# A change to a kernel

A Trainium2 kernel in Tile for eight cores. Each change is traced through the code before it is run; then its result is given, and at the end why.

## The inputs

From the reference program:

~~~python
kernel_name = 'mk_conv_seq_d1_conv_nchw512_372756'
_drawn_inputs = setup_float32
def setup_float32(seed: int = 0):
    np.random.seed(seed)
    _w = jnp.asarray
    def _rec_inputs():
        import jax
        import jax.numpy as jnp
        _gk = jax.random.key(0)
        x = 7.22e-05 + 1 * jax.random.normal(jax.random.fold_in(_gk, 1), (16, 512, 32, 32), jnp.float32)
        return x
    x = _rec_inputs()
    def _L0_conv_setup():
        import jax, jax.numpy as jnp
        import numpy as np
        NUM_GROUPS = 32
        EPS = 1e-06
        NUM_HEADS = 8
        def group_norm32(x, gamma, beta):
            b, c, h, w = x.shape
            xf = x.astype(jnp.float32).reshape(b, NUM_GROUPS, -1)
            mean = xf.mean(axis=-1, keepdims=True)
            var = xf.var(axis=-1, keepdims=True)
            xn = ((xf - mean) * jax.lax.rsqrt(var + EPS)).reshape(b, c, h, w)
            xn = xn * gamma[None, :, None, None] + beta[None, :, None, None]
            return xn.astype(x.dtype)
        key = jax.random.key(0)
        ks = jax.random.split(key, 4)
        b, c, h, w = (16, 512, 32, 32)
        x = jax.random.normal(ks[0], (b, c, h, w), dtype=jnp.float32)
        w_qkv = jax.random.normal(ks[1], (3 * c, c), dtype=jnp.float32) * (1.0 / np.sqrt(c))
        b_qkv = jnp.zeros((3 * c,), dtype=jnp.float32)
        w_proj = jax.random.normal(ks[2], (c, c), dtype=jnp.float32) * (1.0 / np.sqrt(c))
        b_proj = jnp.zeros((c,), dtype=jnp.float32)
        gamma = jnp.ones((c,), dtype=jnp.float32)
        beta = jnp.zeros((c,), dtype=jnp.float32)
        return {'x': x, 'w_qkv': w_qkv, 'b_qkv': b_qkv, 'w_proj': w_proj, 'b_proj': b_proj, 'gamma': gamma, 'beta': beta}
    _L0_conv_all = _L0_conv_setup()
    _L0_conv_in = {k: v for k, v in _L0_conv_all.items() if k in ('w_qkv', 'b_qkv', 'w_proj', 'b_proj', 'gamma', 'beta', )}
    del _L0_conv_all
    return {
        "x": x,
        "L0_conv_w_qkv": _L0_conv_in["w_qkv"],
        "L0_conv_b_qkv": _L0_conv_in["b_qkv"],
        "L0_conv_w_proj": _L0_conv_in["w_proj"],
        "L0_conv_b_proj": _L0_conv_in["b_proj"],
        "L0_conv_gamma": _L0_conv_in["gamma"],
        "L0_conv_beta": _L0_conv_in["beta"],
    }
def setup_float32(seed=0):
    import zlib
    import numpy as np
    out = dict(_drawn_inputs(seed))
    spreads = {'L0_conv_b_qkv': (0.0, 0.1),
     'L0_conv_b_proj': (0.0, 0.1),
     'L0_conv_gamma': (1.0, 0.2),
     'L0_conv_beta': (0.0, 0.1)}
    factors = {}
    for name, (base, spread) in spreads.items():
        noise = np.random.default_rng([zlib.crc32(name.encode()), seed]).standard_normal(out[name].shape)
        drawn = base * np.exp(spread * noise) if base else spread * noise
        out[name] = jnp.asarray(drawn.astype(out[name].dtype))
    for name, factor in factors.items():
        out[name] = (out[name] * factor).astype(out[name].dtype)
    return out
def setup_inputs():
    return {k: jnp.asarray(v).astype(jnp.bfloat16) for k, v in setup_float32(0).items()}
~~~

## The kernel

This version passes the check below.

~~~python
import concourse.bass as bass
import concourse.tile as tile
from concourse import mybir
from concourse.masks import make_identity
from concourse.libnrt import PhysicalAddress
from concourse.kernels.custom_comms.operand import get_peer_info
BF = mybir.dt.bfloat16
F32 = mybir.dt.float32
ACT = mybir.ActivationFunctionType
OP = mybir.AluOpType
ET = mybir.EngineType
L2P = {PhysicalAddress.from_phys(p).to_logical(): PhysicalAddress.from_phys(p) for p in range(128)}
NB = 2
NT = 4
HW = 1024
SCALE = 0.125
CYC = 3
RZ_LO = 1e-30
RZ_HI = 1e30
EPS = 1e-6
SLICES = {0: [(0, 512), (512, 512)], 1: [(0, 512), (512, 256), (768, 256)]}
def input_shard_spec():
    return {"x": (("core_a", "core_b", "hbm"), None, None, None)}
class Step:
    __slots__ = ("b", "si", "n0", "ns", "pair", "ms", "unit")
class Unit:
    __slots__ = ("b", "si", "n0", "ns", "pair", "steps", "idx", "ptiles")
def build_units():
    units = []
    for b in range(NB):
        combos = []
        for si, (n0, ns) in enumerate(SLICES[b]):
            for pair in range(4):
                combos.append((si, n0, ns, pair))
        for si, n0, ns, pair in combos:
            u = Unit()
            u.b, u.si, u.n0, u.ns, u.pair, u.idx = b, si, n0, ns, pair, len(units)
            u.steps = []
            u.ptiles = {}
            units.append(u)
    steps = []
    for u in units:
        per = 512 // u.ns
        for m0 in range(0, 8, per):
            s = Step()
            s.b, s.si, s.n0, s.ns, s.pair, s.unit = u.b, u.si, u.n0, u.ns, u.pair, u
            s.ms = list(range(m0, m0 + per))
            u.steps.append(len(steps))
            steps.append(s)
    return units, steps
def kernel(tc, ins, outs):
    nc = tc.nc
    out = outs[0]
    x, wqkv, bqkv = ins["x"], ins["L0_conv_w_qkv"], ins["L0_conv_b_qkv"]
    wproj, bproj = ins["L0_conv_w_proj"], ins["L0_conv_b_proj"]
    gamma, beta = ins["L0_conv_gamma"], ins["L0_conv_beta"]
    units, steps = build_units()
    pieces = [(b, si, n0, ns) for b in range(NB) for si, (n0, ns) in enumerate(SLICES[b])]
    LAST = pieces[-1][:2]
    parts = [(p[0], p[1], p[3], c0, c1) for p in pieces for c0, c1 in ([(0, 2), (2, 4)] if p[0] == 1 else [(0, 4)])]
    NEAR = [(1, 2, 3), (4, 5, 6, 7)]
    land = {}
    for b, si, ns, c0, c1 in parts:
        for g in range(2):
            land[b, si, c0, g] = nc.dram_tensor(f"land_{b}_{si}_{c0}_{g}", [len(NEAR[g]), (c1 - c0) * 128, ns], BF)
    redo = [nc.dram_tensor(f"redo_{b}", [8, 512, HW], BF) for b in range(NB)]
    from contextlib import ExitStack
    with ExitStack() as st:
        def pool(name, bufs=1, **kw):
            return st.enter_context(tc.tile_pool(name=name, bufs=bufs, **kw))
        const = pool("const")
        psS = pool("psS", 3, space=bass.MemoryType.PSUM)
        psM = pool("psM", 2, space=bass.MemoryType.PSUM)
        ppool = pool("ppool", 34)
        work = pool("work", 2)
        opool = pool("opool", 3)
        xs = [const.tile([128, NT, HW], BF, name=f"x{b}") for b in range(NB)]
        xn = [const.tile([128, NT, HW], BF, name=f"xn{b}") for b in range(NB)]
        wT = const.tile([128, NT, 1536], BF, name="wT")
        wpT = const.tile([128, NT, 512], BF, name="wpT")
        qk = [[const.tile([128, 2, HW], BF, name=f"qk{b}_{p}") for p in range(4)] for b in range(NB)]
        vv = [[const.tile([128, 8, 65], BF, name=f"v{b}_{m}") for m in range(8)] for b in range(NB)]
        ident = const.tile([128, 128], BF, name="ident")
        gmat = const.tile([128, 128], F32, name="gmat")
        par = const.tile([24, 128], BF, name="par")
        parT = const.tile([128, 24], F32, name="parT")
        bvb = const.tile([128, 512], BF, name="bvb")
        rzall = const.tile([128, 128], F32, name="rzall")
        def xsrc(b, t):
            return x[b, t * 128:(t + 1) * 128].rearrange("p h w -> p (h w)")
        for t in range(NT):
            nc.sync.dma_start(out=xs[0][:, t], in_=xsrc(0, t))
        nc.gpsimd.dma_start(out=par[0:4], in_=gamma.rearrange("(t p) -> t p", p=128))
        nc.gpsimd.dma_start(out=par[4:8], in_=beta.rearrange("(t p) -> t p", p=128))
        nc.gpsimd.dma_start(out=par[8:12], in_=bproj.rearrange("(t p) -> t p", p=128))
        nc.gpsimd.dma_start(out=par[12:24], in_=bqkv.rearrange("(t p) -> t p", p=128))
        for k in range(NT):
            nc.sync.dma_start(out=wT[:, k, 0:1024], in_=wqkv[0:1024, k * 128:(k + 1) * 128], transpose=True)
        for k in range(NT):
            nc.sync.dma_start(out=wT[:, k, 1024:1536], in_=wqkv[1024:1536, k * 128:(k + 1) * 128], transpose=True)
        for k in range(NT):
            nc.sync.dma_start(out=wpT[:, k, :], in_=wproj[:, k * 128:(k + 1) * 128], transpose=True)
        nc.sync.dma_start(out=bvb[:], in_=bqkv[1024:1536].rearrange("(a n) -> a n", a=1).to_broadcast([128, 512]))
        nc.sync.dma_start(out=xs[1][:], in_=x[1].rearrange("(t p) h w -> p t (h w)", p=128))
        st.enter_context(tc.manual_schedule(engines={ET.PE, ET.DVE, ET.Activation, ET.Pool}))
        make_identity(nc, ident[:])
        nc.gpsimd.memset(gmat[:], 1.0 / 16)
        nc.gpsimd.affine_select(out=gmat[:].rearrange("p (g j) -> p g j", j=16), in_=gmat[:].rearrange("p (g j) -> p g j", j=16),
                                pattern=[[-16, 8], [0, 16]], compare_op=OP.is_ge, fill=0.0, base=0, channel_multiplier=1)
        nc.gpsimd.affine_select(out=gmat[:].rearrange("p (g j) -> p g j", j=16), in_=gmat[:].rearrange("p (g j) -> p g j", j=16),
                                pattern=[[16, 8], [0, 16]], compare_op=OP.is_ge, fill=0.0, base=15, channel_multiplier=-1)
        for b in range(NB):
            for m in range(8):
                nc.gpsimd.memset(vv[b][m][:, :, 64:65], 1.0)
        def mm_tile(shape, dtype, name):
            return psM.tile(shape, dtype, name=name, tag="mm")
        wm = const.tile([128, 512], BF, name="wm")
        nc.vector.memset(wm[:], 0.0)
        epst = const.tile([128, 1], F32, name="epst")
        nc.vector.memset(epst[:], EPS)
        sq = const.tile([128, 1], F32, name="sq")
        nc.scalar.activation(sq[:], epst[:], ACT.Sqrt)
        def warm(n):
            wps = mm_tile([128, 512], F32, "wps")
            for i in range(n):
                nc.tensor.matmul(wps[:], wm[:, 0:128], wm[:], start=True, stop=True)
        warm(24)
        ptp = mm_tile([128, 24], BF, "ptp")
        nc.tensor.transpose(ptp[:], par[:], ident[0:24, 0:24])
        gT, bT, bpT, bqT = parT[:, 0:4], parT[:, 4:8], parT[:, 8:12], parT[:, 12:24]
        st2s = [const.tile([128, NT + 1, 2], F32, name=f"st2_{b}") for b in range(NB)]
        abt = [const.tile([128, 2, NT], F32, name=f"ab{b}") for b in range(NB)]
        def stat_tiles(b, halves):
            bss = {}
            for t, hs in halves:
                bss[t] = work.tile([128, 2, 6], F32, name=f"bs{t}")
                for h in hs:
                    nc.vector.bn_stats(bss[t][:, h], xs[b][:, t, h * 512:(h + 1) * 512])
            for t, hs in halves:
                nc.vector.bn_aggr(st2s[b][:, t], bss[t][:, 0:len(hs)].rearrange("p a f -> p (a f)"))
            for t, hs in halves:
                mt = st2s[b][:, t, 0:1]
                nc.vector.scalar_tensor_tensor(st2s[b][:, t, 1:2], mt, mt, st2s[b][:, t, 1:2], op0=OP.mult, op1=OP.add)
                if len(hs) == 1:
                    nc.vector.tensor_scalar(st2s[b][:, t], st2s[b][:, t], 0.5, None, op0=OP.mult)
        def stat_act(b, t, col, lo):
            junk = work.tile([128, HW], BF, name="junk")
            src = xs[b][:, t, lo:HW]
            nc.scalar.activation(junk[:, lo:HW], src, ACT.Identity, scale=1.0 / HW, accum_out=st2s[b][:, col, 0:1])
            nc.scalar.activation(junk[:, lo:HW], src, ACT.Square, scale=1.0 / 32, accum_out=st2s[b][:, col, 1:2])
        def stat_fin(b):
            st2 = st2s[b]
            gp = mm_tile([128, NT, 2], F32, "gp")
            nc.tensor.matmul(gp[:].rearrange("p t k -> p (t k)"), gmat[:], st2[:, 0:NT].rearrange("p t k -> p (t k)"), start=True, stop=(b == 1))
            if b == 0:
                nc.tensor.matmul(gp[:, NT - 1], gmat[:], st2[:, NT], start=False, stop=True)
            gs = work.tile([128, NT, 2], F32, name="gs")
            nc.vector.tensor_copy(gs[:], gp[:])
            var = work.tile([128, NT], F32, name="var")
            nc.vector.tensor_tensor(var[:], gs[:, :, 0], gs[:, :, 0], op=OP.mult)
            nc.vector.tensor_tensor(var[:], gs[:, :, 1], var[:], op=OP.subtract)
            rstd = work.tile([128, NT], F32, name="rstd")
            if b == 0:
                nc.vector.tensor_scalar(var[:], var[:], 0.0, None, op0=OP.max)
                nc.scalar.activation(rstd[:], var[:], ACT.Sqrt, bias=epst[:])
                nc.vector.reciprocal(rstd[:], rstd[:])
            else:
                nc.vector.tensor_scalar(var[:], var[:], 0.0, EPS, op0=OP.max, op1=OP.add)
                ri = rstd[:].bitcast(mybir.dt.int32)
                nc.vector.tensor_scalar(ri, var[:].bitcast(mybir.dt.int32), 1, None, op0=OP.logical_shift_right)
                nc.vector.tensor_scalar(ri, ri, -1, 0x5F3759DF, op0=OP.mult, op1=OP.add)
                tmp = work.tile([128, NT], F32, name="tmp")
                for _ in range(3):
                    nc.gpsimd.tensor_tensor(tmp[:], rstd[:], rstd[:], op=OP.mult)
                    nc.gpsimd.tensor_tensor(tmp[:], tmp[:], var[:], op=OP.mult)
                    nc.gpsimd.tensor_scalar(tmp[:], tmp[:], -0.5, 1.5, op0=OP.mult, op1=OP.add)
                    nc.gpsimd.tensor_tensor(rstd[:], rstd[:], tmp[:], op=OP.mult)
            a, bb = abt[b][:, 0], abt[b][:, 1]
            eng = nc.vector if b == 0 else nc.gpsimd
            eng.tensor_tensor(a, rstd[:], gT, op=OP.mult)
            eng.tensor_tensor(bb, gs[:, :, 0], a, op=OP.mult)
            eng.tensor_tensor(bb, bT, bb, op=OP.subtract)
        def xnorm(b, t):
            a, bb = abt[b][:, 0], abt[b][:, 1]
            if b == 0 and t == 1:
                nc.scalar.activation(xn[b][:, t], xs[b][:, t], ACT.Identity, bias=bb[:, t:t + 1], scale=a[:, t:t + 1])
            elif b == 0:
                nc.vector.tensor_scalar(xn[b][:, t], xs[b][:, t], a[:, t:t + 1], bb[:, t:t + 1], op0=OP.mult, op1=OP.add)
            else:
                nc.gpsimd.tensor_scalar(xn[b][:, t], xs[b][:, t], a[:, t:t + 1], bb[:, t:t + 1], op0=OP.mult, op1=OP.add)
        stat_act(0, 1, 1, 0)
        stat_act(0, 3, 4, 512)
        stat_tiles(0, [(0, (0, 1)), (2, (0, 1)), (3, (0,))])
        nc.vector.tensor_copy(parT[:], ptp[:])
        stat_fin(0)
        warm(9)
        for t in (0, 2, 3, 1):
            xnorm(0, t)
        KORD = (0, 2, 3, 1)
        def f_qk(b, pair, which, half):
            def go():
                ps = mm_tile([128, 512], F32, "qkps")
                ot = which * 4 + pair
                for k in KORD:
                    nc.tensor.matmul(ps[:], wT[:, k, ot * 128:(ot + 1) * 128], xn[b][:, k, half * 512:(half + 1) * 512],
                                     start=(k == KORD[0]), stop=(k == KORD[-1]))
                nc.vector.tensor_scalar(qk[b][pair][:, which, half * 512:(half + 1) * 512], ps[:], bqT[:, ot:ot + 1], None, op0=OP.add)
            return go
        def f_v(b, m):
            def go():
                ps = mm_tile([128, 512], F32, "vps")
                for k in range(NT):
                    nc.tensor.matmul(ps[:], xn[b][:, k, m * 128:(m + 1) * 128], wT[:, k, 1024:1536],
                                     start=(k == 0), stop=(k == NT - 1))
                nc.vector.tensor_tensor(vv[b][m][:, :, 0:64], ps[:].rearrange("p (h d) -> p h d", d=64),
                                        bvb[:].rearrange("p (h d) -> p h d", d=64), op=OP.add)
            return go
        o_tiles = {}
        oT_tiles = {}
        avs = {}
        zoff = [0]
        def f_av(u, es):
            nt = u.ns // 128
            ne = len(es)
            def go():
                av = mm_tile([128, 512], F32, "av")
                for q, e in enumerate(es):
                    for j in range(nt):
                        c = (q * nt + j) * 65
                        for m in range(8):
                            pt, off = u.ptiles[m]
                            nc.tensor.matmul(av[:, c:c + 65], pt[:, e, off + j * 128: off + (j + 1) * 128],
                                             vv[u.b][m][:, u.pair * 2 + e, :], start=(m == 0), stop=(m == 7))
                z0 = zoff[0]
                zoff[0] += ne * nt
                if es[0] == 0:
                    o_tiles[u.idx] = opool.tile([128, nt, 128], BF, name="o", tag="o")
                rz = rzall[:, z0:z0 + ne * nt].rearrange("p (e n a) -> p e n a", e=ne, a=1)
                avv = av[:, 0:ne * nt * 65].rearrange("p (e n d) -> p e n d", e=ne, d=65)
                nc.vector.reciprocal(rz, avv[:, :, :, 64:65])
                ov = o_tiles[u.idx][:, :, es[0] * 64:(es[-1] + 1) * 64].rearrange("p n (e d) -> p e n d", e=ne)
                nc.vector.tensor_tensor(ov, avv[:, :, :, 0:64], rz.to_broadcast([128, ne, nt, 64]), op=OP.mult)
            return go
        def f_tr(u):
            nt = u.ns // 128
            def go():
                key = (u.b, u.si)
                if key not in oT_tiles:
                    oT_tiles[key] = opool.tile([128, 4, u.ns], BF, name=f"oT{u.ns}", tag="oT")
                tp = mm_tile([128, u.ns], BF, "trps")
                for j in range(nt):
                    nc.tensor.transpose(tp[:, j * 128:(j + 1) * 128], o_tiles[u.idx][:, j], ident[:])
                nc.vector.tensor_copy(oT_tiles[key][:, u.pair], tp[:])
            return go
        y_tiles = {}
        def f_proj(b, si, n0, ns, ct):
            def go():
                key = (b, si)
                if ct == 0:
                    y_tiles[key] = opool.tile([128, NT, ns], BF, name=f"y{ns}", tag="y")
                ps = mm_tile([128, ns], F32, "pjps")
                for k in range(NT):
                    nc.tensor.matmul(ps[:], wpT[:, k, ct * 128:(ct + 1) * 128], oT_tiles[key][:, k], start=(k == 0), stop=(k == NT - 1))
                nc.vector.scalar_tensor_tensor(y_tiles[key][:, ct], ps[:], bpT[:, ct:ct + 1], xs[b][:, ct, n0:n0 + ns], op0=OP.add, op1=OP.add)
                if ct == NT - 1:
                    send(b, si, n0, ns, 2 * b, NT)
                elif b == 1 and ct == 1:
                    send(b, si, n0, ns, 0, 2)
            return go
        part_no = {(b, si, c0): i for i, (b, si, _, c0, _) in enumerate(parts)}
        flags = const.tile([1, 8, 16], F32, name="flags")
        cc = st.enter_context(tc.collective(replica_groups=[list(range(8))], shared_outs=[l[:] for l in land.values()] + [r[:] for r in redo] + [flags[:]],
                                            sems=2 * len(parts) + 1 + NB))
        first = [True]
        outr = out.rearrange("(q b) c h w -> b q c (h w)", b=NB)
        outv = out.rearrange("(q b) (t p) h w -> b p q t (h w)", b=NB, p=128)
        def send(b, si, n0, ns, c0, c1):
            recv = [cc.sems[2 * part_no[b, si, c0] + g] for g in range(2)]
            y = y_tiles[b, si]
            ld = [land[b, si, c0, g] for g in range(2)]
            for arm in tc.SwitchCoreId(engines=[ET.Pool, ET.SP], n=128):
                r = arm.logical % 8
                base = arm.logical - r
                if r != 0:
                    pi = get_peer_info(arm.pa, L2P[base])
                    g = 0 if r in NEAR[0] else 1
                    cc.remote_dma(ld[g][NEAR[g].index(r)].rearrange("(t p) n -> p t n", p=128), y[:, c0:c1], remote_sem=recv[g], pid=pi.peer_pid,
                                  routing_id=pi.peer_routing_id, dma_engine_mask=pi.peer_dma_mask)
                else:
                    if first[0]:
                        cc.wait_entry_barrier(synchronizes=[])
                    nc.sync.dma_start(out=outv[b][:, 0, c0:c1, n0:n0 + ns], in_=y[:, c0:c1])
                    for g in range(2):
                        tot = sum(bin(get_peer_info(L2P[base + q], arm.pa).peer_dma_mask).count("1") for q in NEAR[g])
                        cc.wait_inc(recv[g], tot, acquire=[ld[g][:]])
                        nc.sync.dma_start(out=outr[b][NEAR[g][0]:NEAR[g][-1] + 1, c0 * 128:c1 * 128, n0:n0 + ns], in_=ld[g][:])
            first[0] = False
        pre = []
        def last_pre(cts):
            b, si, n0, ns = pieces[-1]
            if LAST not in y_tiles:
                y_tiles[LAST] = opool.tile([128, NT, ns], BF, name="ylast", tag="y")
            for ct in cts:
                ps2 = mm_tile([128, 2, 256], F32, "pl") if ct == 2 else psS.tile([128, 2, 512], F32, name="pl", tag="s")
                pre.append(ps2[:, 0, 0:ns])
                nc.tensor.matmul(pre[ct], ident[:], xs[b][:, ct, n0:n0 + ns], start=True, stop=False)
                for k in range(3):
                    nc.tensor.matmul(pre[ct], wpT[:, k, ct * 128:(ct + 1) * 128], oT_tiles[LAST][:, k], start=False, stop=False)
        def last_fin():
            b, si, n0, ns = pieces[-1]
            y = y_tiles[LAST]
            for ct in range(NT):
                nc.tensor.matmul(pre[ct], wpT[:, 3, ct * 128:(ct + 1) * 128], oT_tiles[LAST][:, 3], start=False, stop=True)
                if ct % 2:
                    nc.scalar.activation(y[:, ct], pre[ct], ACT.Identity, bias=bpT[:, ct:ct + 1])
                    send(b, si, n0, ns, ct - 1, ct + 1)
                else:
                    nc.vector.tensor_scalar(y[:, ct], pre[ct], bpT[:, ct:ct + 1], None, op0=OP.add)
        MM = 0.263
        fill = []
        avq = []
        other = {}
        nsteps = len(steps)
        first_unit = {}
        for u in units:
            first_unit.setdefault((u.b, u.pair), u.steps[0])
        bstart = {0: 0, 1: min(u.steps[0] for u in units if u.b == 1)}
        vdone = [0, 0]
        def add(rel, dl, cost, fn, vb=None):
            fill.append([rel, dl, len(fill), cost, fn, vb])
        B1REL = 30
        half1 = {}
        for u in units:
            if u.n0 >= 512:
                half1.setdefault((u.b, u.pair), u.steps[0])
        for b in range(NB):
            for pair in range(4):
                st0 = first_unit[b, pair]
                for half in range(2):
                    for which in (1, 0):
                        if b == 0 and pair == 0 and half == 0:
                            continue
                        dl = half1[b, pair] - 3 if (half == 1 and which == 0) else st0 + 4 * half - 3
                        add(0 if b == 0 else B1REL, dl, 4 * MM, f_qk(b, pair, which, half))
            for m in range(8):
                add(0 if b == 0 else B1REL, bstart[b] + 10 + m, 4 * MM, f_v(b, m), b)
        lastu = {}
        for u in units:
            lastu[u.b, u.si] = u
            end = u.steps[-1] + 1
            nt = u.ns // 128
            n = len(u.steps)
            for es in ([(0, 1)] if nt <= 2 else [(0,), (1,)]):
                i = 4 * len(avq) + 3
                avq.append((end, i + (n + 2 if i >= 64 else max(16, min(24, 24 - (i - 16) * 8 // 24))), u, f_av(u, es), es[-1] == 1))
        for t in range(NT):
            other.setdefault(12 + 3 * t, []).append(lambda t=t: stat_tiles(1, [(t, (0, 1))]))
        other.setdefault(24, []).append(lambda: stat_fin(1))
        for t in range(NT):
            other.setdefault(25, []).append(lambda t=t: xnorm(1, t))
        S = {}
        def emit_qk(s):
            stp = steps[s]
            t = psS.tile([128, 2, 512], F32, name="s", tag="s")
            S[s] = t
            for i, m in enumerate(stp.ms):
                for e in range(2):
                    q = qk[stp.b][stp.pair]
                    nc.tensor.matmul(t[:, e, i * stp.ns:(i + 1) * stp.ns], q[64 * e:64 * e + 64, 1, m * 128:(m + 1) * 128],
                                     q[64 * e:64 * e + 64, 0, stp.n0:stp.n0 + stp.ns], start=True, stop=True)
        def emit_exp(s):
            stp = steps[s]
            p = ppool.tile([128, 2, 512], BF, name="p", tag="p")
            nc.scalar.activation(p[:], S[s][:], ACT.Exp, scale=SCALE)
            for i, m in enumerate(stp.ms):
                stp.unit.ptiles[m] = (p, i * stp.ns)
        PAV = 1.06
        PJ0 = (66, 84)
        future = {}
        for u in units:
            e = max(a[1] for a in avq if a[2] is u)
            future["tr", u.idx] = (e + 2, u.ns // 128 * 0.066)
            if lastu[u.b, u.si] is u:
                for ct in range(4):
                    future["pj", u.b, u.si, ct] = (PJ0[u.si] + 2 * ct if u.b == 0 else e + 4 + ct * u.ns // 512, 4 * MM * u.ns / 512)
        def rate(s):
            items = [(a[1], PAV) for a in avq] + [(f[1], f[3]) for f in fill] + list(future.values())
            items.sort()
            best, w = 0.0, 0.0
            for d, c in items:
                w += c
                best = max(best, w / max(1, (min(d, nsteps) - s) // CYC + 1))
            return best
        later = []
        def emit_av(s):
            _, _, u, fn, last = avq.pop(0)
            later.append((1, fn))
            if last:
                d, c = future.pop(("tr", u.idx))
                add(s + 1, s + CYC, c, f_tr(u))
                if lastu[u.b, u.si] is u and (u.b, u.si) != LAST:
                    for ct in range(4):
                        d, c = future.pop(("pj", u.b, u.si, ct))
                        add(s + CYC + 1, d if u.b == 0 else s + 2 * CYC + ct * u.ns // 512, c, f_proj(u.b, u.si, u.n0, u.ns, ct))
        for which in (1, 0):
            f_qk(0, 0, which, 0)()
        for q in range(CYC):
            emit_qk(q)
        budget = 0.0
        for c0 in range(0, nsteps, CYC):
            cyc = range(c0, min(nsteps, c0 + CYC))
            s = cyc[-1]
            for q in cyc:
                emit_exp(q)
            budget = min(budget, 0.6) + rate(s)
            for q in cyc:
                for fn in other.pop(q, []):
                    fn()
            while True:
                cand = [f for f in fill if f[0] <= s]
                f = min(cand, key=lambda f: (f[1], f[2])) if cand else None
                a = avq[0] if avq and avq[0][0] <= c0 + 1 and vdone[avq[0][2].b] == 8 else None
                if f is not None and (f[1] <= s or (budget >= f[3] * 0.5 and not (a and a[1] <= f[1]))):
                    fill.remove(f)
                    if f[5] is not None:
                        vdone[f[5]] += 1
                    later.append((2 if f[3] < 0.4 else 0, f[4]))
                    budget -= f[3]
                elif a is not None and (a[1] <= s or budget >= PAV / 2):
                    emit_av(s)
                    budget -= PAV
                else:
                    break
            for _, fn in sorted(later, key=lambda it: it[0]):
                fn()
            later.clear()
            for q in range(s + 1, min(nsteps, s + 1 + CYC)):
                emit_qk(q)
        assert len(avq) <= 1 and all(f[3] < 0.4 for f in fill), (len(avq), fill)
        for f in sorted(fill, key=lambda f: (f[1], f[2])):
            f[4]()
        fill.clear()
        last_pre((0, 1, 2))
        while avq:
            emit_av(nsteps)
        for _, fn in later:
            fn()
        last_pre((3,))
        for f in fill:
            f[4]()
        last_fin()
        g1 = const.tile([128, 128], F32, name="g1")
        g2 = const.tile([128, 128], F32, name="g2")
        gs = const.tile([128, 1], F32, name="gsum")
        ones = const.tile([128, 1], F32, name="ones")
        mine = const.tile([1, 16], F32, name="mine")
        tot = const.tile([1, 1], F32, name="tot")
        toti = const.tile([1, 1], mybir.dt.int32, name="toti")
        nc.vector.memset(ones[:], 1.0)
        nc.vector.tensor_scalar(g1[:], rzall[:], RZ_LO, None, op0=OP.is_ge)
        nc.vector.scalar_tensor_tensor(g2[:], rzall[:], RZ_HI, g1[:], op0=OP.is_le, op1=OP.mult)
        nc.vector.tensor_reduce(gs[:], g2[:], axis=mybir.AxisListType.X, op=OP.add)
        cnt = mm_tile([1, 1], F32, "cnt")
        nc.tensor.matmul(cnt[:], gs[:], ones[:], start=True, stop=True)
        nc.vector.tensor_copy(mine[:], cnt[:].to_broadcast([1, 16]))
        fsem = cc.sems[2 * len(parts)]
        inc = cc.remote_dma_broadcast_einops(flags[:], mine[:], remote_sem=fsem, repeat="R p f -> S p R f")
        cc.wait_inc(fsem, inc, acquire=[flags[:]])
        nc.vector.tensor_reduce(tot[:], flags[:, :, 0], axis=mybir.AxisListType.X, op=OP.add)
        nc.vector.tensor_copy(toti[:], tot[:])
        good = nc.values_load(toti[0:1, 0:1], min_val=0, max_val=8 * 128 * 128)
        def slow(b):
            y = xn[b]
            with tc.For_i(0, HW, 128) as n0:
                oT = opool.tile([128, 4, 128], BF, name="oTs", tag="oT")
                for pair in range(4):
                    o = opool.tile([128, 1, 128], BF, name="os", tag="o")
                    qs = work.tile([128, 128], BF, name="qs")
                    nc.vector.tensor_copy(qs[:], qk[b][pair][:, 0, bass.ds(n0, 128)])
                    for e in range(2):
                        h = slice(64 * e, 64 * e + 64)
                        sc = psS.tile([128, 2, 512], F32, name="sc", tag="s")
                        for m in range(2):
                            nc.tensor.matmul(sc[:, m], qs[h], qk[b][pair][h, 1, m * 512:(m + 1) * 512], start=True, stop=True)
                        scf = sc[:].rearrange("p a f -> p (a f)")
                        mx = work.tile([128, 1], F32, name="mx")
                        nc.vector.tensor_reduce(mx[:], scf, axis=mybir.AxisListType.X, op=OP.max)
                        nc.vector.tensor_scalar(mx[:], mx[:], -SCALE, None, op0=OP.mult)
                        p = ppool.tile([128, 2, 512], BF, name="ps", tag="p")
                        pf = p[:].rearrange("p a f -> p (a f)")
                        nc.scalar.activation(pf, scf, ACT.Exp, scale=SCALE, bias=mx[:])
                        pt = mm_tile([128, 8, 128], BF, "pts")
                        for m in range(8):
                            nc.tensor.transpose(pt[:, m], pf[:, m * 128:(m + 1) * 128], ident[:])
                        pts = ppool.tile([128, 8, 128], BF, name="ptsb", tag="p")
                        nc.vector.tensor_copy(pts[:], pt[:])
                        av = mm_tile([128, 512], F32, "avs")
                        for m in range(8):
                            nc.tensor.matmul(av[:, 0:65], pts[:, m], vv[b][m][:, pair * 2 + e, :], start=(m == 0), stop=(m == 7))
                        rz = work.tile([128, 1], F32, name="rzs")
                        nc.vector.reciprocal(rz[:], av[:, 64:65])
                        nc.vector.tensor_scalar(o[:, 0, h], av[:, 0:64], rz[:], None, op0=OP.mult)
                    tp = mm_tile([128, 128], BF, "tps")
                    nc.tensor.transpose(tp[:], o[:, 0], ident[:])
                    nc.vector.tensor_copy(oT[:, pair], tp[:])
                for ct in range(NT):
                    ps = mm_tile([128, 128], F32, "pjs")
                    for k in range(NT):
                        nc.tensor.matmul(ps[:], wpT[:, k, ct * 128:(ct + 1) * 128], oT[:, k], start=(k == 0), stop=(k == NT - 1))
                    nc.vector.scalar_tensor_tensor(y[:, ct, bass.ds(n0, 128)], ps[:], bpT[:, ct:ct + 1], xs[b][:, ct, bass.ds(n0, 128)], op0=OP.add, op1=OP.add)
            recv = cc.sems[2 * len(parts) + 1 + b]
            for arm in tc.SwitchCoreId(engines=[ET.Pool, ET.SP], n=128):
                r = arm.logical % 8
                base = arm.logical - r
                if r != 0:
                    pi = get_peer_info(arm.pa, L2P[base])
                    cc.remote_dma(redo[b][r].rearrange("(t p) n -> p t n", p=128), y[:], remote_sem=recv, pid=pi.peer_pid,
                                  routing_id=pi.peer_routing_id, dma_engine_mask=pi.peer_dma_mask)
                else:
                    tot_r = sum(bin(get_peer_info(L2P[base + q], arm.pa).peer_dma_mask).count("1") for q in range(1, 8))
                    nc.sync.dma_start(out=outv[b][:, 0], in_=y[:])
                    cc.wait_inc(recv, tot_r, acquire=[redo[b][:]])
                    nc.sync.dma_start(out=outr[b][1:8], in_=redo[b][1:8])
        with tc.If(good != 8 * 128 * 128, preferred_fallthrough_block=False):
            for b in range(NB):
                slow(b)
~~~

## The check

Each version is built for the chip and then run in the instruction-level simulator with its race detector on. The run must end, and the outputs must be finite and agree with the reference within bounds. A version can fail by a data race, a semaphore race, a deadlock, NaN or inf, wrong values, a read of memory that it has not written, or a refusal by the build. The simulator fills memory that was never written with NaN and refuses most reads of bytes that still belong to an earlier tile. Tile gives a tile its slot at its first write; tiles of one tag take their slots in the order in which the code first writes them, while other ready work may be reordered; a deadlock over slots is found when the kernel is built.

## Change 1, to the kernel above

~~~diff
--- before.py
+++ after.py
@@ -58,10 +58,13 @@
     pieces = [(b, si, n0, ns) for b in range(NB) for si, (n0, ns) in enumerate(SLICES[b])]
     LAST = pieces[-1][:2]
     parts = [(p[0], p[1], p[3], c0, c1) for p in pieces for c0, c1 in ([(0, 2), (2, 4)] if p[0] == 1 else [(0, 4)])]
+    SBLAND = [LAST]
     NEAR = [(1, 2, 3), (4, 5, 6, 7)]
     land = {}
     for b, si, ns, c0, c1 in parts:
         for g in range(2):
+            if (b, si) in SBLAND:
+                continue
             land[b, si, c0, g] = nc.dram_tensor(f"land_{b}_{si}_{c0}_{g}", [len(NEAR[g]), (c1 - c0) * 128, ns], BF)
     redo = [nc.dram_tensor(f"redo_{b}", [8, 512, HW], BF) for b in range(NB)]
     from contextlib import ExitStack
@@ -71,7 +74,7 @@
         const = pool("const")
         psS = pool("psS", 3, space=bass.MemoryType.PSUM)
         psM = pool("psM", 2, space=bass.MemoryType.PSUM)
-        ppool = pool("ppool", 34)
+        ppool = pool("ppool", 27)
         work = pool("work", 2)
         opool = pool("opool", 3)
         xs = [const.tile([128, NT, HW], BF, name=f"x{b}") for b in range(NB)]
@@ -268,6 +271,10 @@
                     send(b, si, n0, ns, 0, 2)
             return go
         part_no = {(b, si, c0): i for i, (b, si, _, c0, _) in enumerate(parts)}
+        for b, si, ns, c0, c1 in parts:
+            for g in range(2):
+                if (b, si) in SBLAND:
+                    land[b, si, c0, g] = const.tile([128, len(NEAR[g]), c1 - c0, ns], BF, name=f"land_{b}_{si}_{c0}_{g}")
         flags = const.tile([1, 8, 16], F32, name="flags")
         cc = st.enter_context(tc.collective(replica_groups=[list(range(8))], shared_outs=[l[:] for l in land.values()] + [r[:] for r in redo] + [flags[:]],
                                             sems=2 * len(parts) + 1 + NB))
@@ -284,7 +291,8 @@
                 if r != 0:
                     pi = get_peer_info(arm.pa, L2P[base])
                     g = 0 if r in NEAR[0] else 1
-                    cc.remote_dma(ld[g][NEAR[g].index(r)].rearrange("(t p) n -> p t n", p=128), y[:, c0:c1], remote_sem=recv[g], pid=pi.peer_pid,
+                    i = NEAR[g].index(r)
+                    cc.remote_dma(ld[g][:, i] if (b, si) in SBLAND else ld[g][i].rearrange("(t p) n -> p t n", p=128), y[:, c0:c1], remote_sem=recv[g], pid=pi.peer_pid,
                                   routing_id=pi.peer_routing_id, dma_engine_mask=pi.peer_dma_mask)
                 else:
                     if first[0]:
@@ -293,7 +301,12 @@
                     for g in range(2):
                         tot = sum(bin(get_peer_info(L2P[base + q], arm.pa).peer_dma_mask).count("1") for q in NEAR[g])
                         cc.wait_inc(recv[g], tot, acquire=[ld[g][:]])
-                        nc.sync.dma_start(out=outr[b][NEAR[g][0]:NEAR[g][-1] + 1, c0 * 128:c1 * 128, n0:n0 + ns], in_=ld[g][:])
+                        q0, q1 = NEAR[g][0], NEAR[g][-1] + 1
+                        if (b, si) in SBLAND:
+                            for ct in range(c0, c1):
+                                nc.sync.dma_start(out=outv[b][:, q0:q1, ct, n0:n0 + ns], in_=ld[g][:, :, ct - c0])
+                        else:
+                            nc.sync.dma_start(out=outr[b][q0:q1, c0 * 128:c1 * 128, n0:n0 + ns], in_=ld[g][:])
             first[0] = False
         pre = []
         def last_pre(cts):
@@ -326,8 +339,8 @@
             first_unit.setdefault((u.b, u.pair), u.steps[0])
         bstart = {0: 0, 1: min(u.steps[0] for u in units if u.b == 1)}
         vdone = [0, 0]
-        def add(rel, dl, cost, fn, vb=None):
-            fill.append([rel, dl, len(fill), cost, fn, vb])
+        def add(rel, dl, cost, fn, vb=None, rank=0):
+            fill.append([rel, dl, len(fill), cost, fn, vb, rank])
         B1REL = 30
         half1 = {}
         for u in units:
@@ -382,7 +395,7 @@
             future["tr", u.idx] = (e + 2, u.ns // 128 * 0.066)
             if lastu[u.b, u.si] is u:
                 for ct in range(4):
-                    future["pj", u.b, u.si, ct] = (PJ0[u.si] + 2 * ct if u.b == 0 else e + 4 + ct * u.ns // 512, 4 * MM * u.ns / 512)
+                    future["pj", u.b, u.si, ct] = (PJ0[u.si] + 2 * ct if u.b == 0 else e + 3 + CYC * (ct // 2) * u.ns // 512, 4 * MM * u.ns / 512)
         def rate(s):
             items = [(a[1], PAV) for a in avq] + [(f[1], f[3]) for f in fill] + list(future.values())
             items.sort()
@@ -394,14 +407,14 @@
         later = []
         def emit_av(s):
             _, _, u, fn, last = avq.pop(0)
-            later.append((1, fn))
+            later.append((2, fn))
             if last:
                 d, c = future.pop(("tr", u.idx))
-                add(s + 1, s + CYC, c, f_tr(u))
+                add(s + 1, s + CYC, c, f_tr(u), rank=1)
                 if lastu[u.b, u.si] is u and (u.b, u.si) != LAST:
                     for ct in range(4):
                         d, c = future.pop(("pj", u.b, u.si, ct))
-                        add(s + CYC + 1, d if u.b == 0 else s + 2 * CYC + ct * u.ns // 512, c, f_proj(u.b, u.si, u.n0, u.ns, ct))
+                        add(s + 1, d if u.b == 0 else s + 2 * CYC + CYC * (ct // 2) * u.ns // 512, c, f_proj(u.b, u.si, u.n0, u.ns, ct), rank=3)
         for which in (1, 0):
             f_qk(0, 0, which, 0)()
         for q in range(CYC):
@@ -424,7 +437,7 @@
                     fill.remove(f)
                     if f[5] is not None:
                         vdone[f[5]] += 1
-                    later.append((2 if f[3] < 0.4 else 0, f[4]))
+                    later.append((f[6], f[4]))
                     budget -= f[3]
                 elif a is not None and (a[1] <= s or budget >= PAV / 2):
                     emit_av(s)
~~~

### Trace

1. Hunks in order.
 - `SBLAND = [LAST]`: piece (1,2) gets no DRAM `land`.
 - `ppool` goes from 34 to 27 slots of tag "p".
 - Four const SBUF tiles `[128, len(NEAR[g]), c1 - c0, ns]` join `land`, and so `shared_outs`.
 - `send`: the remote destination is `ld[g][:, i]`.
 - `send`, core 0: one store per `ct` from `ld[g][:, :, ct - c0]`.
 - `add` gains `rank`; `later` is sorted by it: qk and v 0, tr 1, av 2, proj 3.
 - Proj `rel` becomes `s + 1`; the b=1 proj deadlines and their `future` entries move.

2. SBUF space. (1,2) has ns=256 and parts (0,2),(2,4). For g=0 a tile takes 3*2*256*2 = 3072 B a partition, for g=1 4096 B; two parts give 14336 B. A "p" tile is 2*512*2 = 2048 B, and seven fewer free 14336 B. All are multiples of 32 B, so the sum equals that of the version that built.

3. New operands. Source `y[:, c0:c1]` is [128,2,256]; destination `ld[g][:, i]` is [128,2,256]. The store's `outv[b][:, q0:q1, ct, n0:n0+ns]` is [128,3 or 4,256], and `ld[g][:, :, ct - c0]` matches. Partitions stay in dim 0 on the SBUF side, which the Trainium skill (DMA) requires. `LAST` sends only (0,2) and (2,4), from `last_fin`, so every `land` key exists.

4. Can core 0 read land bytes before they land? Each of cores 1..7 writes its own index `i`; NEAR covers all seven. The store follows `cc.wait_inc(recv[g], tot, acquire=[ld[g][:]])`, with `tot` summing the masks of exactly those peers, and `recv` is one semaphore per (part, g). `dma_engine_mask` is unchanged, so the engine count does not move. Each tile is a separate bufs=1 const tile with no earlier tenant. An SBUF tile as shared destination is also what `flags[:]` is: listed in `shared_outs`, written by a remote DMA, read after `wait_inc`. The internals of readiness signalling are not printed.

5. Transposes beside remote writes into SBUF: the skill's hang page warns of this pairing. All `transpose=True` loads fill `wT` and `wpT`; the sent `y` depends on products using them. On core 0 the incoming writes come at the last piece, behind its own sends and the peers' whole computation. Tile also serializes transposes against remote-DMA sends. No overlap arises in practice from these lines.

6. Does 27 slots deadlock exp against av? `exp(q)` needs the slot of step q-27. That tile holds both e halves, so it frees only after the unit's last av. `qk(q+3)` needs the psS slot that `exp(q)` reads, and PE runs in written order. So the second av of an eight-step unit u must be written no later than the cycle holding exp(8u+27). Unit 0: cycle c0=27 (s=29), but deadline of k=1 is 7+24=31, forced only at c0=30. That would be a cycle of waits unless the budget brings it sooner. Unit 1: needed by c0=33, deadline 39. Unit 2: by c0=42, deadline 45. Unit 3: deadline 50, forced at c0=48, needed by 51. Unit 4: 56 against exp(59). Later b=0 second avs have 8u+23, b=1 ones are shorter.

7. The budget by hand. Costs: q and v 1.052, av 1.06. Deadlines: q 1,5,5,9; v 10–17; q 13,13,17,21,21,25; k0 27; q 29; k1 31; k2 35; q 37; k3 39; k4 42; k5 45; q 45.
 - s=2: the densest prefix is 13 items by 16 over 5 cycles, rate 2.74; 3 items, budget -0.42.
 - s=5: 10 items over 4, 2.63; 2 items, left 0.11.
 - s=8: 8 over 3, 2.81; 3 items, -0.25.
 - s=11: 5 over 2, 2.63; 2 items, 0.28.
 - s=14: 3 over 1, 3.16; 3 items, 0.28.
 - s=17: the b=1 work with deadlines to about 93 sets about 2.45; 3 items, -0.4. `vdone[0]` is 8.
 - s=20: 2 items, near 0.
 - s=23: k0 and q29, about 0.3 left.
 - s=26: k1 first, then k2 and q37.
 k1 is therefore written at c0=24, one cycle before c0=27. At s=29 the forced tr costs 0.26 and k3 follows, ahead of 33; k5 comes around c0=30, ahead of 42. The earliest margin is one cycle, and even a rate of 2.3 throughout places k1 (21st) by c0=27. An av written in the same cycle as its exp is harmless too, since it only reads steps up to 8u+7 and precedes the next `emit_qk`.

8. Does tr before av read an unwritten `o`? tr has `rel = s + 1` after the av that finished it, so that av was flushed in an earlier cycle. Its deadline `s + CYC` forces it in the next cycle. Moving it ahead of that cycle's avs frees "o" slots earlier.

9. Could proj run before its tr, now that both have `rel` s+1? tr is forced in that cycle, and the sort puts rank 1 before rank 3, even if proj was picked first. `ct` order: equal deadlines fall to `f[2]`, which grows across the consecutive adds, and the sort is stable; so `ct == 0` makes `y` first. `oT` slots: piece 3's first tr near step 105 reuses piece 0's, whose proj deadlines end at 72; piece 4's reuses piece 1's, ending at 90.

10. The build assert. k31 has end 128 > 127, so one av stays. At s=127 every remaining deadline falls in one cycle, so `rate` covers k30 (deadline 129). Piece (1,1): k27 forced by s=119 gives proj deadlines 125 and 126, both met. Leftover tr costs 0.132 < 0.4. `last_pre((0, 1, 2))` then finds pairs 0–2 written by the flushed trs; the last tr runs before `last_fin`. `later.append((2, fn))` still unpacks as pairs.

11. Weighing. The riskiest access is `exp(27)` into unit 0's slot with 27 bufs; `budget >= PAV / 2` writes k1 at c0=24 and closes it. Next comes the remote write into SBUF, closed by `acquire=[ld[g][:]]`. No fault was found; the forecast is that it passes, with residual risk of a slot deadlock or a builder limit.

Verdict before the run: it passes the check (chance of passing: 83 in 100).

### Result

The version passed the check.

## Why change 1 passed

A near version deadlocked:

~~~text
concourse.bass_interp.DeadlockException: Deadlock detected!
Tile p_540 (needed by I-541, InstActivation from kernel.py::374) is waiting for a slot of tag 'p' (without tag= or offset=, a tile's tag is its name) of pool 'ppool' (bufs=23); all of that tag's slots are held by p_308, p_310, p_312, p_341, p_343, p_345, p_368, p_370, p_372, p_401, p_403, p_405, p_428, p_430, p_432, p_466, p_468, p_470, p_504, p_506, p_508, p_536, p_538.
Tile s_595 (needed by I-596, InstMatmult from kernel.py::369) is waiting for a slot of tag 's' (without tag= or offset=, a tile's tag is its name) of pool 'psS' (bufs=3); all of that tag's slots are held by s_533, s_589, s_592.
[cut]
~~~

From that version to this one (the hunks that bear on the fault; 8 others are left out):

~~~diff
--- before.py
+++ after.py
@@ -72,5 +75,5 @@
         psS = pool("psS", 3, space=bass.MemoryType.PSUM)
         psM = pool("psM", 2, space=bass.MemoryType.PSUM)
-        ppool = pool("ppool", 23)
+        ppool = pool("ppool", 27)
         work = pool("work", 2)
         opool = pool("opool", 3)
~~~

The riskiest edit is the slot count of tag 'p', now `pool("ppool", 27)`. Rule, from the code and the slot settings: `exp(q)` needs the slot of step q-27, freed only after the last av of that step's unit. `qk(q+3)` needs the psS slot that `exp(q)` reads, and the PE keeps written order. So unit 0's second av must be written by cycle c0=27.

The near version shows the limit. Its 23 held tiles, p_308 to p_538, step in threes. Each cycle takes 15 ids for exp and qk and 6 for each qk or v fill. The 5 ids of `stat_tiles`, first called at c0=12, first appear in the fifth group (gap 38 = 15 + 18 + 5). So p_308 is step 0 and p_540 step 23, in cycle c0=21. Between I-541 and s_589 lie 47 ids: `stat_tiles` 5, one `f_qk` 6, one `f_av` 36. That is only unit 0's first av. Its second is written after s_595 (step 26). That tile needs a slot held by s_533 (step 23), whose exp waits for p_540.

With 27 slots the first reuse is `exp(27)` at c0=27. The trace's budget writes the second av at c0=24, one cycle earlier. That exact cycle is in no printed output, but the pass agrees. The SBUF landing tiles are kept right by `acquire=[ld[g][:]]`, which makes the stores wait for the count.

The trace in hindsight. Step 6 decided it: the last cycle for unit 0's second av, checked in step 7. Nothing those two steps say of unit 0's second av is false. Recounted: av deadlines 27, 31, 35, 39, 42, 45; 14336 B freed and used; 128 steps. Step 7's fills per cycle, 3, 2, 3, 2, 3, 3, 2, then k0 with q29, fit the near version's id gaps 33, 27, 33, 27, 38, 38, 32 and 47. Its rate "about 2.45" at s=17 is an estimate. Step 4 names unprinted readiness signalling; step 5's "in practice" is partly a guess. Its "behind its own sends" is false: in `send`, core 0's arm issues no `remote_dma`, only local stores, and nothing printed orders a peer's write behind them. Step 8's "forces it in the next cycle" fails for a tr added at s=125, whose deadline 128 lies past the last cycle's s=127. The loop over `fill` after the assert writes any tr left over, so no harm follows. The pass settles the slot doubt and the builder limit for this version; for transposes beside remote writes on a chip it settles nothing (not run).

To carry over. When a change cuts the slots of a tag shared by a software-pipelined schedule, find the first reuse and run the emission loop by hand to see whether the last reader of the old tile is written before the in-order engine blocks on that reuse.
